# A change to a kernel

A Trainium2 kernel in raw Bass for eight cores. Each change is traced through the code before it is run; then its result is given, and at the end why.

## The inputs

From the reference program:

~~~python
kernel_name = 'mk_seq_preln_d1_jaxref_2048_41bc7e'
def setup_inputs(seed: int = 0):
    np.random.seed(seed)
    _w = jnp.asarray
    def _L0_attn_setup():
        import jax, jax.numpy as jnp
        import numpy as np
        B, S, DIM = (2, 2048, 2048)
        H, HD = (16, 128)
        WIN = 512
        ROPE_BASE = 10000.0
        INIT_STD = 0.02
        def _rope(x, cos, sin):
            x1 = x[..., 0::2]
            x2 = x[..., 1::2]
            c = cos[None, None]
            s = sin[None, None]
            r1 = x1 * c - x2 * s
            r2 = x1 * s + x2 * c
            return jnp.stack([r1, r2], axis=-1).reshape(x.shape)
        key = jax.random.key(seed)
        ks = jax.random.split(key, 5)
        x = jax.random.normal(ks[0], (B, S, DIM), dtype=jnp.float32)
        Wq = jax.random.normal(ks[1], (DIM, DIM), dtype=jnp.float32) * INIT_STD
        Wk = jax.random.normal(ks[2], (DIM, DIM), dtype=jnp.float32) * INIT_STD
        Wv = jax.random.normal(ks[3], (DIM, DIM), dtype=jnp.float32) * INIT_STD
        Wo = jax.random.normal(ks[4], (DIM, DIM), dtype=jnp.float32) * INIT_STD
        return {'x': x, 'Wq': Wq, 'Wk': Wk, 'Wv': Wv, 'Wo': Wo}
    _L0_attn_in = _L0_attn_setup()
    def _L0_ffn_setup():
        import jax, jax.numpy as jnp
        import numpy as np
        key = jax.random.key(seed)
        k1, k2, k3, k4, k5 = jax.random.split(key, 5)
        B, L, H, N = (2, 2048, 2048, 8192)
        x = jax.random.normal(k1, (B, L, H), dtype=jnp.float32)
        W0 = jax.random.normal(k2, (N, H), dtype=jnp.float32) * (1.0 / np.sqrt(H))
        bias0 = jax.random.normal(k3, (N,), dtype=jnp.float32) * 0.02
        W1 = jax.random.normal(k4, (H, N), dtype=jnp.float32) * (1.0 / np.sqrt(N))
        bias1 = jax.random.normal(k5, (H,), dtype=jnp.float32) * 0.02
        return {'x': x, 'W0': W0, 'bias0': bias0, 'W1': W1, 'bias1': bias1}
    _L0_ffn_in = _L0_ffn_setup()
    _d = {
        "L0_attn_x": _L0_attn_in["x"],
        "L0_attn_Wq": _L0_attn_in["Wq"],
        "L0_attn_Wk": _L0_attn_in["Wk"],
        "L0_attn_Wv": _L0_attn_in["Wv"],
        "L0_attn_Wo": _L0_attn_in["Wo"],
        "L0_ffn_W0": _L0_ffn_in["W0"],
        "L0_ffn_bias0": _L0_ffn_in["bias0"],
        "L0_ffn_W1": _L0_ffn_in["W1"],
        "L0_ffn_bias1": _L0_ffn_in["bias1"],
    }
    _x0 = _d["L0_attn_x"]
    _d["L0_attn_x"] = jax.random.normal(jax.random.fold_in(jax.random.key(seed), 1), (2, 8192, 2048), dtype=_x0.dtype)
    del _x0
    return _d
~~~

## The kernel

This version passes the check below. Parts that the changes do not touch are left out, as marked.

~~~python
import numpy as np
import ml_dtypes
from contextlib import ExitStack
import concourse.bass as bass
import concourse.mybir as mybir
from concourse.bass_utils import run_bass_kernel_spmd
F32 = mybir.dt.float32
BF16 = mybir.dt.bfloat16
AF = mybir.ActivationFunctionType
OP = mybir.AluOpType
BF = ml_dtypes.bfloat16
B, S, D, H, HD, WIN = 2, 8192, 2048, 16, 128, 512
TOWN = 2048
CTX = TOWN + WIN
DFF = 8192
SCALE = float(HD) ** -0.5
NEGM = -1.0e9
EPS = 1e-5
NU = 8
NT1 = CTX // 128
NT2 = TOWN // 128
NPROJ = 28 * NU
NITEM = NPROJ + 4 * NT2
NSTEP = 32 * NU
NGRP = NSTEP // 4
WR1 = 8
WR2 = 7
NKC, NVC, NQC = 6, 6, 4
# ... lines 29 to 39 left out
ITEMS = proj_items()
ITEM_AT = {it: k for k, it in enumerate(ITEMS)}
LAST_OF_BLOCK = {(u, b): max(k for k, it in enumerate(ITEMS[:NPROJ]) if it[1:3] == (u, b))
                 for u in range(NU) for b in range(5)}
ROPES = [k for k, it in enumerate(ITEMS) if it[0] in "KQ"]
# ... lines 45 to 49 left out
def step_of(i):
    u, r = divmod(i, 32)
    qb, r = divmod(r, 8)
    hh, qc = divmod(r, 4)
    return u, qb, hh, qc
def last_step(u, qb):
    return (u * 4 + qb) * 8 + 7
# ... lines 57 to 63 stand in the diff
        pos = 28 * u + 14 + r * 7 / 8
    return int(2 * pos)
def plan():
    at = {}
    for i in range(NSTEP):
# ... lines 69 to 118 stand in the diff
                ev.append(("T2", (w - 5) // 4, 0))
# ... lines 120 to 126 stand in the diff
    ev += [("F2", 1, fc) for fc in range(4)]
    return ev
PLAN = plan()
T_USE = {}
for _e in PLAN:
    if _e[0] in ("T", "T2"):
        T_USE[_e] = len(T_USE)
def evicted(k):
    if ITEMS[k][0] == "V":
        return "sVev", V_NO[k] + 1
    return "sDrel", DREL_NO[k] + 1
# ... lines 138 to 148 left out
    half, r = divmod(j, 128)
# ... lines 150 to 153 left out
    half, kind, a, q = ring2(j)
# ... lines 155 to 157 left out
def build_nc():
    nc = bass.Bass("TRN2", target_bir_lowering=False, dynamic_dma_scratch_size=16384)
    def dram_in(name, shape, dtype=F32):
        return nc.dram_tensor(name, shape, dtype, kind="ExternalInput").ap()
# ... lines 162 to 167 left out
    bias1_b = dram_in("bias1_b", [128, D])
# ... lines 169 to 172 left out
    y_sp = nc.dram_tensor("y_sp", [TOWN, D], F32, kind="Internal").ap()
# ... lines 174 to 176 left out
    def sb(name, cols, dtype, kb):
        return nc.alloc_sbuf_tensor_at(name, [128, cols], dtype, offset=base + int(kb * KB))
# ... lines 179 to 183 left out
    msk = sb("msk_s", 3200, BF16, 144)
    sneg = [sb(f"sneg{j}", 640, F32, 150.25 + 2.5 * j) for j in range(2)]
    pex = [sb(f"pex{j}", 640, BF16, 155.25 + 1.25 * j) for j in range(3)]
    pT = [sb(f"pT{j}", 3072, BF16, 159 + 5 * j) for j in range(2)]
    ost = [sb(f"ost{j}", 512, BF16, 169 + j) for j in range(2)]
    tab = [sb(f"tab{j}", 1024, F32, 172 + 4 * j) for j in range(2)]
    e2 = [sb(f"e2{j}", 512, F32, 180 + 2 * j) for j in range(2)]
# ... lines 191 to 194 left out
    lnb = [sb(f"lnb{j}", D, BF16, 160 + 4 * j) for j in range(2)]
    wo = [sb(f"wo{j}", 8192, BF16, 16 * j) for j in range(4)]
    oT = [sb("oT0", 8192, BF16, 188), sb("oT1", 8192, BF16, 64)]
    yt = [sb(f"yt{j}", D, F32, 80 + 8 * j) for j in range(3)]
    l2s = [sb(f"l2s{j}", D, BF16, 104 + 4 * j) for j in range(2)]
    ln2b = [sb(f"ln2b{j}", D, BF16, 172 + 4 * j) for j in range(2)]
# ... lines 201 to 208 stand in the diff
    stats = sb("stats", 48, F32, 204.5625)
    aggr = sb("aggr", 8, F32, 204.8125)
    nmean = sb("nmean", 4, F32, 204.875)
    rstdl = sb("rstdl", 4, F32, 204.9375)
    rstd = sb("rstd", 4, F32, 205)
    nmr = sb("nmr", 4, F32, 205.0625)
    mneg = sb("mneg", 8, F32, 205.125)
    sums = sb("sums", 8, F32, 205.1875)
    rec = sb("rec", 8, F32, 205.25)
# ... lines 218 to 243 stand in the diff
        with nc.Block() as blk:
            @blk.gpsimd
            def _(p):
                for j in range(6 * NU):
                    u, r = divmod(j, 6)
# ... lines 249 to 262 left out
                for fc in range(4):
                    p.wait_ge(sem["sP"], LAST_OF_BLOCK[(NU - 1, fc)] + 1)
                    for q in range(4):
                        p.dma_start(wo[fc][:, q * 2048:(q + 1) * 2048],
                                    wo_r[4 * fc + q, :, :]).then_inc(sem[f"sWo{fc}"], 16)
                p.wait_ge(sem["sO"], NGRP)
                for j in range(256):
                    half, kind, a, q = ring2(j)
                    if j >= WR2:
                        name, value = ring2_end(j - WR2)
                        p.wait_ge(sem[name], value)
                    src = w0_r[a, :, :] if kind == "w0" else w1_r[16 * a + q, :, :]
                    p.dma_start(wf[j % WR2][:], src).then_inc(sem[f"sWf{j % WR2}"], 16)
            @blk.sync
            def _(s):
# ... lines 278 to 282 left out
                        if n > 0:
                            s.wait_ge(sem[f"sOst{j}"], 16 * n)
# ... lines 285 to 300 stand in the diff
                        if t >= 4:
                            s.wait_ge(sem["sLn"], t - 3)
                        s.dma_start(xb[t % 4][:], x_ctx[t * 128:(t + 1) * 128, :]
                                    ).then_inc(sem[f"sX{t % 4}"], 16)
                    elif ev[0] == "TB":
                        n = ev[1]
                        if n >= 2:
                            uo, bo = divmod(n - 2, 5)
                            lastk = max(k for k in ROPES if k <= LAST_OF_BLOCK[(uo, bo)])
                            s.wait_ge(sem["sKQ"], ROPE_NO[lastk] + 1)
# ... lines 311 to 317 stand in the diff
                        gi = ev[1]
                        u, qb, hh, _q = step_of(4 * gi)
                        h = 2 * u + hh
                        s.wait_ge(sem["sOe"], gi + 1)
                        s.dma_start(o_sp[qb, :, h * 512:(h + 1) * 512], ost[gi % 2][:]
                                    ).then_inc(sem[f"sOst{gi % 2}"], 16)
# ... lines 324 to 327 left out
                    elif ev[0] == "P" and ev[2] == 0:
                        k = ev[1]
                        w = k - NPROJ
                        if w == -4:
                            s.wait_ge(sem["sP"], LAST_OF_BLOCK[(NU - 2, 4)] + 1)
                            s.dma_start(yt[0][:], x_ctx[WIN:WIN + 128, :]
                                        ).then_inc(sem["sXy0"], 16)
                        if w == -2:
                            s.wait_ge(sem["sP"], ITEM_AT[("K", NU - 1, 4, 1)] + 1)
# ... lines 337 to 342 stand in the diff
                        if w == 8:
                            ost_done(4 * (8 * (NU - 1)) // 4 + 3)
# ... lines 345 to 349 left out
                        if w == 34:
                            ost_done(NGRP - 1)
                            s.wait_ge(sem["sP"], NPROJ + 32)
                            s.dma_start(oT[1][:], o_sp[3, :, :]).then_inc(sem["sOT1"], 16)
                        if w == 46:
                            s.wait_ge(sem["sL2s0"], 16 * 4)
                            s.wait_ge(sem["sL2s1"], 16 * 4)
# ... lines 357 to 370 stand in the diff
                    elif ev[0] == "T2" and ev[2] == 1:
                        t = ev[1]
                        s.wait_ge(sem["sTc"], T_USE[("T2", t, 1)] + 1)
                        s.dma_start(l2_sp[t // 8, :, t % 8, :], l2s[t % 2][:]
                                    ).then_inc(sem[f"sL2s{t % 2}"], 16)
                    elif ev[0] == "F1":
                        if ev[1:] == (0, 60):
# ... lines 378 to 384 stand in the diff
                        if half == 0 and fc == 0:
                            s.wait_ge(sem["sL2s0"], 16 * 8)
                            s.wait_ge(sem["sL2s1"], 16 * 8)
                            s.wait_ge(sem["sF1"], 64)
                            s.dma_start(l2T[:].rearrange("p (t f) -> p t f", t=8), l2_sp[1, :, :, :]
                                        ).then_inc(sem["sL2ld"], 16)
                        for t in range(8):
                            ei = 32 * half + 8 * fc + t
# ... lines 393 to 403 stand in the diff
                for ev in PLAN:
                    if ev[0] == "LT":
                        t = ev[1]
                        tn.wait_ge(sem["sLn"], t + 1)
                        for r, done, name in ((0, "sLTa", "sLda"), (1, "sLTb", "sLdb")):
                            if t:
                                tn.wait_ge(sem[name], t)
                            for jj in range(8):
                                ic = 8 * r + jj
                                ins = tn.transpose(
                                    psS16[:, r * 1024 + jj * 128:r * 1024 + (jj + 1) * 128],
                                    lnb[t % 2][:, ic * 128:(ic + 1) * 128], idm[:])
                            ins.then_inc(sem[done], 1)
# ... lines 417 to 426 stand in the diff
                                    tn.wait_ge(sem["sLda"], 4 * (b + 1))
# ... lines 428 to 439 left out
                        if kind in "KQ":
                            w = wr[(6 * u + x + (4 if kind == "Q" else 0)) % WR1]
                            for i in range(8 * half, 8 * half + 8):
                                ins = tn.matmul(pb, w[:, i * 128:(i + 1) * 128],
                                                ln1T[b][:, i * 512:(i + 1) * 512],
# ... lines 445 to 452 stand in the diff
                                                            i * 512 + (tt + 1) * 128],
                                                w[:, (i % 8) * 256:(i % 8 + 1) * 256],
                                                start=(i == 0), stop=(i == 15))
                        else:
                            ob = oT[(u // 4) % 2]
                            for h in range(8 * half, 8 * half + 8):
                                ins = tn.matmul(pb, ob[:, h * 512 + (u % 4) * 128:
# ... lines 460 to 462 left out
                        if half == 1:
                            ins.then_inc(sem["sP"], 1)
                    elif ev[0] == "S":
                        i = ev[1]
                        u, qb, hh, qc = step_of(i)
# ... lines 468 to 492 stand in the diff
                        n = T_USE[ev]
                        tn.wait_ge(sem["sNrm"], i + 1)
                        if n:
                            tn.wait_ge(sem["sTc"], n)
                        for j in range(5):
                            ins = tn.transpose(psT16[:, j * 128:(j + 1) * 128],
                                               pex[i % 3][:, j * 128:(j + 1) * 128], idm[:])
                        ins.then_inc(sem["sT"], 1)
                    elif ev[0] == "O":
                        gi = ev[1]
                        u, qb, hh, _q = step_of(4 * gi)
                        tn.wait_ge(sem["sTc"], T_USE[("T", 4 * gi + 3)] + 1)
                        tn.wait_ge(sem["sVev"], V_NO[ITEM_AT[("V", u, qb + 1, 1)]] + 1)
                        if gi:
                            tn.wait_ge(sem["sOe"], gi)
                        for n, jc in enumerate((3, 4, 0, 1, 2, 5, 6, 7)):
                            lo, hi = max(0, jc - 4), min(3, jc)
                            vt = vc[(5 * u + qb + jc // 4) % NVC][
                                :, (jc % 4) * 256 + hh * 128:(jc % 4) * 256 + (hh + 1) * 128]
                            off = lo * 640 + (jc - lo) * 128
                            cnt = hi - lo + 1
                            if cnt == 1:
                                src = pT[gi % 2][:, off:off + 128]
# ... lines 516 to 522 stand in the diff
                        t, r = ev[1:]
                        n = T_USE[ev]
                        if r == 0:
                            tn.wait_ge(sem["sLa2"], t + 1)
                        tn.wait_ge(sem["sTc"], n)
                        for jj in range(8):
                            ic = 8 * r + jj
                            ins = tn.transpose(psT16[:, jj * 128:(jj + 1) * 128],
                                               ln2b[t % 2][:, ic * 128:(ic + 1) * 128], idm[:])
                        ins.then_inc(sem["sT"], 1)
                    elif ev[0] == "F1":
# ... lines 534 to 546 stand in the diff
                            tn.wait_ge(sem["sGel"], 64 * half + n - 1)
                        lv = l2T[:].rearrange("p (t i c) -> p t i c", t=8, i=16)
                        for i in range(16):
                            for c in range(2):
                                ins = tn.matmul(pp[:, c * 512:(c + 1) * 512],
# ... lines 552 to 554 left out
                        ins.then_inc(sem["sF1"], 1)
                    elif ev[0] == "F2":
                        half, fc = ev[1:]
# ... lines 558 to 560 left out
                        for t, n in F2_ORDER:
# ... lines 562 to 565 left out
                            if n == 0:
                                if fc:
                                    tn.wait_ge(sem["sFe"], 8 * fn - 8 + t + 1)
# ... lines 569 to 573 left out
                                    tn.wait_ge(sem["sFe"], 28 + t + 1)
# ... lines 575 to 579 left out
                            bk = (t + 4) % 8 if half == 0 else t
# ... lines 581 to 584 left out
                                ins.then_inc(sem["sF2"], 1)
                            elif t == 7 and n % 4 == 3 and 7 <= n < 56:
                                ins.then_inc(sem["sW1"], 1)
            @blk.scalar
            def _(sc):
                al = [0]
                def rstd_chain(t, done, src, dst, free):
# ... lines 592 to 604 left out
                    sc.wait_ge(sem["sAl"], al[0])
                    if free is not None:
                        sc.wait_ge(sem[free[0]], free[1])
                    return sc.activation(dst[:], src[:], AF.Identity, scale=rstd[:, j:j + 1],
                                         bias=nmr[:, j:j + 1])
                for ev in PLAN:
                    if ev[0] == "L":
                        t = ev[1]
                        ins = rstd_chain(t, ("sSt", t + 1), xb[t % 4], lnb[t % 2],
                                         ("sLTb", t - 1) if t >= 2 else None)
                        ins.then_inc(sem["sLn"], 1)
                    elif ev[0] == "LT":
                        t = ev[1]
                        sc.wait_ge(sem["sLTb"], t + 1)
                        dst = ln1T[t // 4][:].rearrange("p (i s) -> p i s", i=16)[
                            :, 8:16, (t % 4) * 128:(t % 4 + 1) * 128]
                        sc.copy(dst, psS16[:, 1024:2048].rearrange("p (i s) -> p i s", i=8)
                                ).then_inc(sem["sLdb"], 1)
# ... lines 623 to 629 stand in the diff
                        if kind in "KQ":
# ... lines 631 to 640 stand in the diff
                            if c >= NVC:
                                uo, bo = divmod(c - NVC, 5)
                                sc.wait_ge(sem["sO"], chunk_end(uo, bo) // 4 + 1)
                            sc.copy(vc[c % NVC][:, x * 512:(x + 1) * 512], pb
                                    ).then_inc(sem["sVev"], 1)
                    elif ev[0] == "E":
                        i = ev[1]
                        sc.wait_ge(sem["sTtr"], i + 1)
                        if i >= 3:
                            sc.wait_ge(sem["sT"], T_USE[("T", i - 3)] + 1)
                        sc.activation(pex[i % 3][:], sneg[i % 2][:], AF.Exp,
# ... lines 652 to 663 stand in the diff
                        ins = rstd_chain(t, ("sYs", t + 1), yt[t % 3], ln2b[t % 2], free)
                        ins.then_inc(sem["sLa2"], 1)
                    elif ev[0] == "F1":
                        half, n = ev[1:]
                        if half == 0 and n == 0:
                            sc.wait_ge(sem["sB0"], 16)
                        if half == 0 and n == 40:
                            for j in range(3):
                                sc.wait_ge(sem[f"sYst{j}"], 16 * ((NT2 - 1 - j) // 3 + 1))
# ... lines 673 to 691 stand in the diff
                        j = t % 4
                        v.wait_ge(sem[f"sX{j}"], 16 * (t // 4 + 1))
                        so = (t % 2) * 24
                        for q in range(4):
                            ins = v.bn_stats(stats[:, so + 6 * q:so + 6 * q + 6],
                                             xb[j][:, q * 512:(q + 1) * 512])
                        ins.then_inc(sem["sRec"], 1)
# ... lines 699 to 704 left out
                        v.tensor_scalar(nmean[:, j:j + 1], aggr[:, 2 * j:2 * j + 1], -1.0, None,
                                        OP.mult).then_inc(sem["sSt"], 1)
                    elif ev[0] == "LT":
# ... lines 708 to 711 left out
                        v.tensor_copy(dst, psS16[:, 0:1024].rearrange("p (i s) -> p i s", i=8)
                                      ).then_inc(sem["sLda"], 1)
# ... lines 714 to 720 stand in the diff
                            v.wait_ge(sem[f"sTab{n % 2}"], 16 * (n // 2 + 1))
                            v.wait_ge(sem["sE2"], r + 1)
                            v.tensor_tensor(tt1[r % 2][:], pb, tab[n % 2][:, 0:512], OP.mult
                                            ).then_inc(sem["sDrel"], 1)
                            v.tensor_tensor(tt2[r % 2][:], e2[r % 2][:], tab[n % 2][:, 512:1024],
                                            OP.mult).then_inc(sem["sRp"], 1)
# ... lines 727 to 738 left out
                            v.tensor_tensor(dst[:, x * 512:(x + 1) * 512], tt1[r % 2][:],
                                            tt2[r % 2][:], OP.add).then_inc(sem["sKQ"], 1)
                        elif kind == "Y":
                            t, fc = u, b
# ... lines 743 to 747 left out
                            v.tensor_tensor(yc, pb, yc, OP.add).then_inc(sem["sDrel"], 1)
                            v.wait_ge(sem["sDrel"], DREL_NO[k] + 1)
                            so = (t % 2) * 24
                            v.bn_stats(stats[:, so + 6 * fc:so + 6 * fc + 6], yc
                                       ).then_inc(sem["sYa"], 1)
                    elif ev[0] == "LA":
# ... lines 754 to 756 left out
                        v.wait_ge(sem["sYa"], 4 * t + 4)
                        v.bn_aggr(aggr[:, 2 * j:2 * j + 2], stats[:, so:so + 24]
                                  ).then_inc(sem["sRec"], 1)
                        nst[0] += 1
# ... lines 761 to 766 stand in the diff
                        if i == 0:
                            v.wait_ge(sem["sMsk"], 16)
                            v.wait_ge(sem["sLn"], NT1)
# ... lines 770 to 784 stand in the diff
                        i = ev[1]
# ... lines 786 to 788 left out
                        nst[0] += 1
# ... lines 790 to 803 stand in the diff
                            v.wait_ge(sem[f"sL2s{t % 2}"], 16 * (t // 2))
                        v.wait_ge(sem["sT"], T_USE[ev] + 1)
                        v.tensor_copy(l2s[t % 2][:, r * 1024:(r + 1) * 1024], psT16[:, 0:1024]
# ... lines 807 to 824 stand in the diff
    wq = np.asarray(inputs["L0_attn_Wq"], dtype=np.float32)
# ... lines 826 to 847 left out
    bias1_b = np.ascontiguousarray(np.broadcast_to(b1.reshape(1, D), (128, D)))
# ... lines 849 to 861 left out
        pos = np.maximum(np.arange(r0, r0 + CTX), 0).astype(np.float32)
# ... lines 863 to 872 left out
        for qc in range(4):
# ... lines 874 to 878 left out
        msk = np.concatenate(slabs, axis=1).astype(BF)
# ... lines 880 to 892 left out
~~~

## The check

Each version is built for the chip and then run in the instruction-level simulator with its race detector on. The run must end, and the outputs must be finite and agree with the reference within bounds. A version can fail by a data race, a semaphore race, a deadlock, NaN or inf, wrong values, a read of memory that it has not written, or a refusal by the build. The simulator fills memory that was never written with NaN and refuses most reads of bytes that still belong to an earlier tile. The race detector takes semaphore waits and drains, with what follows from them, as order. Queue order serves between TensorE's matmuls and transposes, except in the row-tile case below; on another engine it does not order a compute instruction's write after an earlier compute instruction's read, whatever the distance. It also counts as data races, when nothing orders them, two engines on one PSUM bank and 32-partition quadrant, reads included; two matmuls from different row tiles of one tiling mode into one bank and quadrant; and two Pool instructions in which different Q7 cores both read or both write the same 16 partitions, the cores being counted from each operand's start partition. A wait on an engine's compute instruction covers its earlier compute instructions. Most reads of SBUF or PSUM bytes last written under another tensor's name are refused, padding included.

## Change 1, to the kernel above

~~~diff
--- before.py
+++ after.py
@@ -57,7 +57,7 @@
 def step_slot(i):
     u, r = divmod(i, 32)
     if u == 0:
-        pos = 22 + r * 6 / 8
+        pos = 23 + r * 23 / 32
     elif u == 1:
         pos = 46 + r * 6 / 8
     else:
@@ -69,50 +69,55 @@
         h = step_slot(i)
         assert h not in at
         at[h] = i
+    drain = {step_slot(NSTEP - 1) + 2 * d: NSTEP - 1 + d for d in (1, 2, 3, 4)}
     lns = {}
     for t in range(4, NT1):
         b, j = divmod(t, 4)
-        h = 2 * (LAST_OF_BLOCK[(0, b - 2)] + 1 if b > 1 else 0) + (2 * j if b == 1 else 3 * j)
-        lns.setdefault(h, []).append(("L", t))
-        lns.setdefault(h + 2, []).append(("LT", t))
+        h = 2 * (LAST_OF_BLOCK[(0, b - 2)] + 1 if b > 1 else 0) + (2 * j + 2 if b == 1 else 3 * j + 2)
+        assert h not in lns
+        lns[h] = t
     ev = [("X", t) for t in range(4)] + [("TB", 0), ("TB", 1)]
     for t in range(4):
         ev += [("L", t), ("X", t + 4)]
         if t:
             ev.append(("LT", t - 1))
-    ev.append(("LT", 3))
+    ev += [("L", 4), ("X", 8), ("LT", 3), ("L", 5), ("X", 9)]
     blocks = {2 * LAST_OF_BLOCK[(u, b)] + 2: 5 * u + b for u in range(NU) for b in range(5)}
     wo_ready = {2 * LAST_OF_BLOCK[(NU - 1, b)] + 2: b for b in range(4)}
     for h in range(2 * NITEM):
         k, half = divmod(h, 2)
         i = at.get(h)
-        for what, t in lns.get(h, ()):
-            ev.append((what, t))
-            if what == "L" and t + 4 < NT1:
-                ev.append(("X", t + 4))
-            if t == NT1 - 1 and what == "LT":
-                ev.append(("MSK", 0))
-        if i is not None:
-            ev.append(("S", i))
         if not half and k:
             ev.append(("RA", k - 1))
         if i is not None:
-            ev.append(("E", i))
+            ev += [("S", i), ("E", i)]
         if not half and k:
             ev.append(("RD", k - 1))
             if ITEMS[k - 1][0] == "Y" and ITEMS[k - 1][2] == 3:
                 ev.append(("LA", ITEMS[k - 1][1]))
+            if ITEMS[k - 1][0] == "Y" and ITEMS[k - 1][2] == 0 and ITEMS[k - 1][1]:
+                ev.append(("YB", ITEMS[k - 1][1] - 1))
+        if h in lns:
+            t = lns[h]
+            ev.append(("LT", t))
+            if t + 2 < NT1:
+                ev.append(("L", t + 2))
+                if t + 6 < NT1:
+                    ev.append(("X", t + 6))
+            if t + 2 == NT1 - 1:
+                ev.append(("MSK", 0))
         if h in blocks and blocks[h] + 2 < 5 * NU:
             ev.append(("TB", blocks[h] + 2))
         ev.append(("P", k, half))
+        if i is None:
+            i = drain.get(h)
         if i is not None:
-            ev.append(("N", i))
-            if i:
-                ev.append(("T", i - 1))
-            if i >= 2 and (i - 2) % 4 == 3:
-                ev.append(("O", (i - 2) // 4))
-            if i == NSTEP - 1:
-                ev += [("T", i), ("O", NGRP - 1)]
+            if 1 <= i <= NSTEP:
+                ev.append(("N", i - 1))
+            if 2 <= i <= NSTEP + 1:
+                ev.append(("T", i - 2))
+            if i >= 3 and (i - 3) % 4 == 3:
+                ev.append(("O", (i - 3) // 4))
         if ITEMS[k][0] == "Y" and half:
             w = k - NPROJ
             if w % 4 == 1 and w >= 5:
@@ -120,7 +125,7 @@
             if w % 4 == 2 and w >= 6:
                 ev.append(("T2", (w - 6) // 4, 1))
     ev += [("RD", NITEM - 1), ("LA", NT2 - 1), ("F1", 0, 0), ("T2", NT2 - 1, 0),
-           ("F1", 0, 1), ("T2", NT2 - 1, 1)]
+           ("F1", 0, 1), ("T2", NT2 - 1, 1), ("YB", NT2 - 1)]
     ev += [("F1", 0, n) for n in range(2, 64)]
     ev += [("F2", 0, fc) for fc in range(4)]
     ev += [("F1", 1, n) for n in range(64)]
@@ -201,8 +206,8 @@
     wf = [sb(f"wf{j}", 2048, BF16, 112 + 4 * j) for j in range(WR2)]
     l2T = sb("l2T", 8 * 2048, BF16, 140)
     g = [sb(f"g{n}", 1024, BF16, 2 * n if n < 56 else 188 + 2 * (n - 56)) for n in range(64)]
-    b1c = [sb(f"b1c{j}", 512, F32, 172 + 2 * j) for j in range(2)]
-    yb = [sb(f"yb{j}", 512, F32, 176 + 2 * j) for j in range(6)]
+    b1t = sb("b1t", D, F32, 180)
+    yb = [sb(f"yb{j}", 512, F32, 172 + 2 * j) for j in range(8)]
     idm = sb("idm_s", 128, BF16, 204)
     bias0 = sb("bias0_s", 64, F32, 204.25)
     eps_t = sb("eps_t", 1, F32, 204.5)
@@ -218,26 +223,33 @@
     ctx = ExitStack()
     with ctx:
         e = ctx.enter_context
-        psA = e(nc.psum_tensor("psA", [128, 1024], F32))
-        psB = e(nc.psum_tensor("psB", [128, 1024], F32))
-        psS = e(nc.psum_tensor("psS", [128, 1024], F32))
-        psTO = e(nc.psum_tensor("psTO", [128, 1024], F32))
-        pairs = [psA, psB, psS, psTO]
-        psS16 = psS.bitcast(BF16)
-        psT16 = psTO.bitcast(BF16)
+        with (nc.psum_tensor("psP", [128, 1536], F32) as psP,
+              nc.psum_tensor("psT", [128, 512], F32) as psT,
+              nc.psum_tensor("psS", [128, 1536], F32) as psS,
+              nc.psum_tensor("psO", [128, 512], F32) as psO):
+            psS16 = psS.bitcast(BF16)
+            psT16 = psT.bitcast(BF16)
+        wide = [e(nc.psum_tensor(f"psW{j}", [128, 1024], F32)) for j in range(4)]
         def bank(n):
-            return pairs[n // 2][:, (n % 2) * 512:(n % 2) * 512 + 512]
+            return wide[n // 2][:, (n % 2) * 512:(n % 2) * 512 + 512]
+        def pbank(k):
+            return psP[:, (k % 3) * 512:(k % 3) * 512 + 512]
+        def score(i):
+            c0 = 0 if i % 2 == 0 else 896
+            return psS[:, c0:c0 + 640]
+        def pieces(i, n0):
+            cuts = sorted({0, n0, 512 if i % 2 == 0 else 128, 640})
+            return list(zip(cuts[:-1], cuts[1:]))
         names = (["sIdm", "sB0", "sMsk", "sSt", "sAl", "sLn", "sLTa", "sLTb", "sLda", "sLdb",
                   "sP", "sVev", "sDrel", "sE2", "sRp", "sKQ", "sS", "sMka", "sTtr", "sE", "sRec",
                   "sNrm", "sT", "sTc", "sO", "sOe", "sYa", "sYs", "sLa2", "sF1", "sGel",
-                  "sF2", "sW1", "sFe", "sBd", "sL2ld"]
+                  "sF2", "sW1", "sFe", "sB1", "sYadd", "sL2ld"]
                  + [f"sX{j}" for j in range(4)] + [f"sTab{j}" for j in range(2)]
                  + [f"sWr{j}" for j in range(WR1)] + [f"sWf{j}" for j in range(WR2)]
                  + [f"sWo{j}" for j in range(4)] + [f"sOst{j}" for j in range(2)]
                  + [f"sOT{j}" for j in range(2)] + [f"sXy{j}" for j in range(3)]
                  + [f"sYst{j}" for j in range(3)] + [f"sL2s{j}" for j in range(2)]
-                 + [f"sB1c{j}" for j in range(2)] + [f"sYb{j}" for j in range(6)]
-                 + [f"sOut{j}" for j in range(6)])
+                 + [f"sYb{j}" for j in range(8)] + [f"sOut{j}" for j in range(8)])
         sem = {n: e(nc.semaphore(n)) for n in names}
         def chunk_end(u, b):
             return last_step(u, min(b, 3))
@@ -285,16 +297,11 @@
                 def load_yb(ei):
                     half, r = divmod(ei, 32)
                     fc, t = divmod(r, 8)
-                    if t == 0:
-                        if 4 * half + fc >= 2:
-                            s.wait_ge(sem["sBd"], 8 * (4 * half + fc - 1))
-                        s.dma_start(b1c[fc % 2][:], bias1_b[:, fc * 512:(fc + 1) * 512]
-                                    ).then_inc(sem[f"sB1c{fc % 2}"], 16)
-                    if ei >= 6:
-                        s.wait_ge(sem[f"sOut{ei % 6}"], 16 * (ei // 6))
+                    if ei >= 8:
+                        s.wait_ge(sem[f"sOut{t}"], 16 * (ei // 8))
                     row = (half * 8 + t) * 128
-                    s.dma_start(yb[ei % 6][:], y_sp[row:row + 128, fc * 512:(fc + 1) * 512]
-                                ).then_inc(sem[f"sYb{ei % 6}"], 16)
+                    s.dma_start(yb[t][:], y_sp[row:row + 128, fc * 512:(fc + 1) * 512]
+                                ).then_inc(sem[f"sYb{t}"], 16)
                 for ev in PLAN:
                     if ev[0] == "X":
                         t = ev[1]
@@ -311,7 +318,7 @@
                         s.dma_start(tab[n % 2][:], tab_in[n % 5, :, :]
                                     ).then_inc(sem[f"sTab{n % 2}"], 16)
                     elif ev[0] == "MSK":
-                        s.wait_ge(sem["sLn"], NT1)
+                        s.wait_ge(sem["sLn"], NT1 - 1)
                         s.dma_start(msk[:], msk_in).then_inc(sem["sMsk"], 16)
                         s.dma_start(bias0[:], bias0_t).then_inc(sem["sB0"], 16)
                     elif ev[0] == "O":
@@ -337,6 +344,8 @@
                             s.dma_start(yt[1][:], x_ctx[WIN + 128:WIN + 256, :]
                                         ).then_inc(sem["sXy1"], 16)
                         if w == 1:
+                            s.wait_ge(sem["sKQ"], len(ROPES))
+                            s.dma_start(b1t[:], bias1_b).then_inc(sem["sB1"], 16)
                             s.wait_ge(sem["sP"], NPROJ)
                             s.dma_start(yt[2][:], x_ctx[WIN + 256:WIN + 384, :]
                                         ).then_inc(sem["sXy2"], 16)
@@ -357,14 +366,13 @@
                             s.wait_ge(sem["sO"], NGRP)
                             s.dma_start(l2T[:].rearrange("p (t f) -> p t f", t=8), l2_sp[0, :, :, :]
                                         ).then_inc(sem["sL2ld"], 16)
-                    elif ev[0] == "LA":
-                        t = ev[1]
-                        s.wait_ge(sem["sYa"], 4 * t + 4)
+                    elif ev[0] == "YB":
+                        t = ev[1]
+                        s.wait_ge(sem["sYadd"], t + 1)
                         s.dma_start(y_sp[t * 128:(t + 1) * 128, :], yt[t % 3][:]
                                     ).then_inc(sem[f"sYst{t % 3}"], 16)
                         tn = t + 2
                         if 3 <= tn < NT2:
-                            s.wait_ge(sem["sLa2"], tn - 2)
                             s.wait_ge(sem[f"sYst{tn % 3}"], 16 * (tn // 3))
                             s.dma_start(yt[tn % 3][:], x_ctx[WIN + tn * 128:WIN + (tn + 1) * 128, :]
                                         ).then_inc(sem[f"sXy{tn % 3}"], 16)
@@ -378,7 +386,7 @@
                             s.wait_ge(sem["sTc"], len(T_USE))
                             for j in range(3):
                                 s.wait_ge(sem[f"sYst{j}"], 16 * ((NT2 - 1 - j) // 3 + 1))
-                            for ei in range(4):
+                            for ei in range(8):
                                 load_yb(ei)
                     elif ev[0] == "F2":
                         half, fc = ev[1:]
@@ -393,11 +401,12 @@
                             row = (half * 8 + t) * 128
                             s.wait_ge(sem["sFe"], ei + 1)
                             s.dma_start(out[row:row + 128, fc * 512:(fc + 1) * 512],
-                                        yb[ei % 6][:]).then_inc(sem[f"sOut{ei % 6}"], 16)
-                            if ei + 4 < 64:
-                                load_yb(ei + 4)
-                for j in range(6):
-                    s.wait_ge(sem[f"sOut{j}"], 16 * ((63 - j) // 6 + 1))
+                                        yb[t][:]).then_inc(sem[f"sOut{t}"], 16)
+                        if 4 * half + fc < 7:
+                            for t in range(8):
+                                load_yb(32 * half + 8 * fc + 8 + t)
+                for t in range(8):
+                    s.wait_ge(sem[f"sOut{t}"], 16 * 8)
             @blk.tensor
             def _(tn):
                 tn.wait_ge(sem["sIdm"], 16)
@@ -417,10 +426,10 @@
                     elif ev[0] == "P":
                         k, half = ev[1:]
                         kind, u, b, x = ITEMS[k]
-                        pb = bank(k % 4)
+                        pb = pbank(k)
                         if half == 0:
-                            if k >= 4:
-                                name, value = evicted(k - 4)
+                            if k >= 3:
+                                name, value = evicted(k - 3)
                                 tn.wait_ge(sem[name], value)
                             if kind in "KVQ":
                                 if u == 0 and kind == "K" and x == 0:
@@ -445,8 +454,7 @@
                                                 start=(i == 0), stop=(i == 15))
                         elif kind == "V":
                             tt = 2 * x + half
-                            pv = pairs[(k % 4) // 2][:, (k % 2) * 512 + half * 256:
-                                                     (k % 2) * 512 + half * 256 + 256]
+                            pv = psP[:, (k % 3) * 512 + half * 256:(k % 3) * 512 + half * 256 + 256]
                             for i in range(16):
                                 w = wr[(6 * u + 2 + i // 8) % WR1]
                                 ins = tn.matmul(pv, ln1T[b][:, i * 512 + tt * 128:
@@ -468,25 +476,20 @@
                         if hh == 0 and qc == 0:
                             lastk = ITEM_AT[("Q", u, qb + 1, 1)]
                             tn.wait_ge(sem["sKQ"], ROPE_NO[lastk] + 1)
-                        if i:
-                            tn.wait_ge(sem["sTtr"], i)
+                        if i >= 2:
+                            tn.wait_ge(sem["sTtr"], i - 1)
                         else:
                             tn.wait_ge(sem["sLda"], NT1)
                             tn.wait_ge(sem["sLdb"], NT1)
                         qt = qc_[(4 * u + qb) % NQC][:, hh * 512 + qc * 128:hh * 512 + (qc + 1) * 128]
                         k0 = kc[(5 * u + qb) % NKC]
                         k1 = kc[(5 * u + qb + 1) % NKC]
+                        ps = score(i)
                         n0 = 512 - qc * 128
-                        ins = tn.matmul(psS[:, 0:n0], qt,
-                                        k0[:, hh * 512 + qc * 128:hh * 512 + 512],
-                                        start=True, stop=True)
-                        if qc:
-                            ins = tn.matmul(psS[:, n0:512], qt,
-                                            k1[:, hh * 512:hh * 512 + qc * 128],
+                        for lo, hi in pieces(i, n0):
+                            kt, c0 = (k0, hh * 512 + qc * 128) if lo < n0 else (k1, hh * 512 - n0)
+                            ins = tn.matmul(ps[:, lo:hi], qt, kt[:, c0 + lo:c0 + hi],
                                             start=True, stop=True)
-                        ins = tn.matmul(psS[:, 512:640], qt,
-                                        k1[:, hh * 512 + qc * 128:hh * 512 + (qc + 1) * 128],
-                                        start=True, stop=True)
                         ins.then_inc(sem["sS"], 1)
                     elif ev[0] == "T":
                         i = ev[1]
@@ -516,7 +519,7 @@
                             else:
                                 src = pT[gi % 2][:, off:off + cnt * 512].rearrange(
                                     "p (q c) -> p q c", c=512)[:, :, 0:128]
-                            ins = tn.matmul(psTO[:, 512 + lo * 128:512 + (hi + 1) * 128], vt, src,
+                            ins = tn.matmul(psO[:, lo * 128:(hi + 1) * 128], vt, src,
                                             start=(n == 0), stop=(n == 7))
                         ins.then_inc(sem["sO"], 1)
                     elif ev[0] == "T2":
@@ -534,13 +537,15 @@
                         half, n = ev[1:]
                         j = 128 * half + n
                         tn.wait_ge(sem[f"sWf{j % WR2}"], 16 * (j // WR2 + 1))
-                        pp = pairs[2 * half + n % 2]
+                        pp = wide[2 * half + n % 2]
                         if n == 0:
                             tn.wait_ge(sem["sL2ld"], 16 * (half + 1))
-                        if half == 0 and n < 2:
-                            for k in range(NITEM - 4 + 2 * n, NITEM - 2 + 2 * n):
+                        if half == 0 and n == 0:
+                            for k in range(NITEM - 3, NITEM):
                                 name, value = evicted(k)
                                 tn.wait_ge(sem[name], value)
+                        elif half == 0 and n == 1:
+                            tn.wait_ge(sem["sTc"], T_USE[("T2", NT2 - 1, 0)] + 1)
                         elif half == 1 and n < 2:
                             tn.wait_ge(sem["sFe"], 24 + 2 * n + 2)
                         else:
@@ -623,7 +628,7 @@
                     elif ev[0] == "RA":
                         k = ev[1]
                         kind, u, b, x = ITEMS[k]
-                        pb = bank(k % 4)
+                        pb = pbank(k)
                         if kind == "Y":
                             continue
                         sc.wait_ge(sem["sP"], k + 1)
@@ -631,10 +636,9 @@
                             r = ROPE_NO[k]
                             if r >= 2:
                                 sc.wait_ge(sem["sRp"], r - 1)
-                            pr = pairs[(k % 4) // 2]
-                            c0 = (k % 2) * 512
-                            sc.copy(e2[r % 2][0:64, :], pr[64:128, c0:c0 + 512])
-                            sc.copy(e2[r % 2][64:128, :], pr[0:64, c0:c0 + 512]
+                            c0 = (k % 3) * 512
+                            sc.copy(e2[r % 2][0:64, :], psP[64:128, c0:c0 + 512])
+                            sc.copy(e2[r % 2][64:128, :], psP[0:64, c0:c0 + 512]
                                     ).then_inc(sem["sE2"], 1)
                         else:
                             c = 5 * u + b
@@ -652,12 +656,20 @@
                                       bias=mneg[:, i % 8:i % 8 + 1], scale=-1.0,
                                       accum_out=sums[:, i % 8:i % 8 + 1]
                                       ).then_inc(sem["sE"], 1)
+                    elif ev[0] == "T":
+                        i = ev[1]
+                        gi, qc = divmod(i, 4)
+                        if gi >= 2 and qc == 0:
+                            sc.wait_ge(sem["sO"], gi - 1)
+                        sc.wait_ge(sem["sT"], T_USE[ev] + 1)
+                        sc.copy(pT[gi % 2][:, qc * 640:(qc + 1) * 640], psT16[:, 0:640]
+                                ).then_inc(sem["sTc"], 1)
                     elif ev[0] == "O":
                         gi = ev[1]
                         sc.wait_ge(sem["sO"], gi + 1)
                         if gi >= 2:
                             sc.wait_ge(sem[f"sOst{gi % 2}"], 16 * (gi // 2))
-                        sc.copy(ost[gi % 2][:], psTO[:, 512:1024]).then_inc(sem["sOe"], 1)
+                        sc.copy(ost[gi % 2][:], psO[:]).then_inc(sem["sOe"], 1)
                     elif ev[0] == "LA":
                         t = ev[1]
                         free = ("sT", T_USE[("T2", t - 2, 1)] + 1) if t >= 2 else None
@@ -673,19 +685,12 @@
                             for j in range(2):
                                 sc.wait_ge(sem[f"sL2s{j}"], 16 * 8)
                         sc.wait_ge(sem["sF1"], 64 * half + n + 1)
-                        sc.activation(g[n][:], pairs[2 * half + n % 2][:], AF.Gelu,
+                        sc.activation(g[n][:], wide[2 * half + n % 2][:], AF.Gelu,
                                       bias=bias0[:, n:n + 1]).then_inc(sem["sGel"], 1)
             @blk.vector
             def _(v):
                 v.memset(eps_t[:], EPS)
                 nst = [0]
-                def b1_add(ei):
-                    half, r = divmod(ei, 32)
-                    fc = r // 8
-                    v.wait_ge(sem[f"sYb{ei % 6}"], 16 * (ei // 6 + 1))
-                    v.wait_ge(sem[f"sB1c{fc % 2}"], 16 * (2 * half + fc // 2 + 1))
-                    v.tensor_tensor(yb[ei % 6][:], yb[ei % 6][:], b1c[fc % 2][:], OP.add
-                                    ).then_inc(sem["sBd"], 1)
                 for ev in PLAN:
                     if ev[0] == "L":
                         t = ev[1]
@@ -714,7 +719,7 @@
                     elif ev[0] == "RD":
                         k = ev[1]
                         kind, u, b, x = ITEMS[k]
-                        pb = bank(k % 4)
+                        pb = pbank(k)
                         if kind in "KQ":
                             r = ROPE_NO[k]
                             n = 5 * u + b
@@ -761,6 +766,13 @@
                         v.wait_ge(sem["sRec"], nst[0])
                         v.tensor_scalar(nmean[:, j:j + 1], aggr[:, 2 * j:2 * j + 1], -1.0, None,
                                         OP.mult).then_inc(sem["sYs"], 1)
+                    elif ev[0] == "YB":
+                        t = ev[1]
+                        if t == 0:
+                            v.wait_ge(sem["sB1"], 16)
+                        v.wait_ge(sem["sLa2"], t + 1)
+                        v.tensor_tensor(yt[t % 3][:], yt[t % 3][:], b1t[:], OP.add
+                                        ).then_inc(sem["sYadd"], 1)
                     elif ev[0] == "S":
                         i = ev[1]
                         u, qb, hh, qc = step_of(i)
@@ -770,15 +782,18 @@
                         if i >= 2:
                             v.wait_ge(sem["sE"], i - 1)
                         v.wait_ge(sem["sS"], i + 1)
+                        ps = score(i)
                         if qb == 0:
                             slab = 640 * (qc + 1)
-                            sc_, mk_ = psS[:, 0:640], msk[:, slab:slab + 640]
+                            sc_, mk_ = ps, msk[:, slab:slab + 640]
                         else:
-                            sc_ = psS[:].rearrange("p (h c) -> p h c", h=2)[:, :, 0:128]
+                            c0 = 384 * (i % 2)
+                            sc_ = psS[:].rearrange("p (h c) -> p h c", h=3)[
+                                :, i % 2:i % 2 + 2, c0:c0 + 128]
                             mk_ = msk[:, 0:1024].rearrange("p (h c) -> p h c", h=2)[:, :, 0:128]
                         v.tensor_tensor(sc_, sc_, mk_, OP.add).then_inc(sem["sMka"], 1)
                         v.wait_ge(sem["sMka"], i + 1)
-                        v.tensor_scalar(sneg[i % 2][:], psS[:, 0:640], -SCALE, 3.0e38,
+                        v.tensor_scalar(sneg[i % 2][:], ps, -SCALE, 3.0e38,
                                         OP.mult, OP.min, accum_out=mneg[:, i % 8:i % 8 + 1]
                                         ).then_inc(sem["sTtr"], 1)
                     elif ev[0] == "N":
@@ -790,14 +805,6 @@
                         v.wait_ge(sem["sRec"], nst[0])
                         v.tensor_scalar(pex[i % 3][:], pex[i % 3][:], rec[:, c:c + 1], None,
                                         OP.mult).then_inc(sem["sNrm"], 1)
-                    elif ev[0] == "T":
-                        i = ev[1]
-                        gi, qc = divmod(i, 4)
-                        if gi >= 2 and qc == 0:
-                            v.wait_ge(sem["sO"], gi - 1)
-                        v.wait_ge(sem["sT"], T_USE[ev] + 1)
-                        v.tensor_copy(pT[gi % 2][:, qc * 640:(qc + 1) * 640], psT16[:, 0:640]
-                                      ).then_inc(sem["sTc"], 1)
                     elif ev[0] == "T2":
                         t, r = ev[1:]
                         if r == 0 and t >= 2:
@@ -807,18 +814,13 @@
                                       ).then_inc(sem["sTc"], 1)
                     elif ev[0] == "F2":
                         half, fc = ev[1:]
-                        if half == 0 and fc == 0:
-                            for ei in range(3):
-                                b1_add(ei)
                         for t in range(8):
                             ei = 32 * half + 8 * fc + t
                             bk = (t + 4) % 8 if half == 0 else t
-                            v.wait_ge(sem["sBd"], ei + 1)
+                            v.wait_ge(sem[f"sYb{t}"], 16 * (ei // 8 + 1))
                             v.wait_ge(sem["sF2"], ei + 1)
-                            v.tensor_tensor(yb[ei % 6][:], bank(bk), yb[ei % 6][:], OP.add
+                            v.tensor_tensor(yb[t][:], bank(bk), yb[t][:], OP.add
                                             ).then_inc(sem["sFe"], 1)
-                            if ei + 3 < 64:
-                                b1_add(ei + 3)
     return nc
 def _host_prep(inputs):
     x = np.asarray(inputs["L0_attn_x"], dtype=np.float32)
~~~

### Trace

**Step 1. The hunks, in order.**
- `step_slot`: unit 0's steps start at 23 and are spread by 23/32.
- `plan`: `drain` added; LT/L/X rearranged; RA moves before S; N, T and O lag one, two and three steps behind S; new `YB` events.
- SBUF: `b1c` goes; `b1t` (8 KiB at 180) appears; `yb` becomes eight slots at 172 to 188.
- PSUM: `psP` (3 banks), `psT` (1), `psS` (3), `psO` (1), then four `psW` over the same space; `pbank`, `score`, `pieces`.
- Semaphores: `sBd`, `sB1c` go; `sB1`, `sYadd` come; `sYb` and `sOut` become eight each.
- sync: `load_yb`, MSK, `b1t` load, YB store, out stores.
- tensor: `pbank`, `evicted(k - 3)`, S waits `sTtr >= i - 1`, pieces, `psO`, F1 on `wide`.
- scalar: `psP` copies; takes over the T copy; O reads `psO`; gelu reads `wide`.
- vector: `b1_add` goes; `YB` add; S uses `score(i)`; T copy removed; F2 uses `yb[t]`.

**Step 2. Schedule numbers.** For u = 0, slot = int(46 + 1.4375 r): S(0) at 46, S(1) at 47, S(2) at 48, S(16) at 69, S(31) at 90. Unit 1 starts at 92, so the `assert h not in at` holds at this seam. Taking blocks in order with four items in block 0 and six in the next ones, LT(4) to LT(7) land at 2, 4, 6, 8, LT(8) at 10, and LT(19) at 43, before S(0) at 46. `proj_items` is left out, so these LT positions are conditional.

**Step 3. PSUM map.** A bank is 512 fp32 columns. `psP` takes banks 0 to 2, `psT` bank 3, `psS` banks 4 to 6, `psO` bank 7: eight exactly. The with-block closes and `wide[0..3]` takes 0-1, 2-3, 4-5, 6-7 if the allocator reuses freed space in order, which it must, since no ninth bank exists. Capacity closes.

**Step 4. Score regions.** Even i: `psS` columns 0 to 639, that is all of bank 4 and columns 0-127 of bank 5. Odd i: columns 896 to 1535, that is the last 128 columns of bank 5 and all of bank 6. The pieces for odd i, qc = 1, n0 = 384 are 0-128, 128-384, 384-640; none crosses a bank. For even i, qc = 2, n0 = 256: 0-256, 256-512, 512-640. Legal. The masked view with h = 3 for odd i gives 896-1023 and 1408-1535, the first and last 128 of the score; correct. The columns are disjoint, but both parities use bank 5.

**Step 5. Does anything keep TensorE out of bank 5 while VectorE works on the previous score?** PE at S(i) waits `tn.wait_ge(sem["sTtr"], i - 1)` for i >= 2, which proves steps 0 to i-2 finished, not i-1. For i = 1 the branch is `else`: only `sLda` and `sLdb` at NT1, already met at S(0). VectorE at S(0) waits `sMsk`, `sLn` and `sS >= 1`, then adds the mask over `ps`, all 640 columns here (qb = 0), and then reads `ps` in the `tensor_scalar`. Both touch bank 5. PE at S(1) writes piece 0-128 into bank 5, columns 896-1023, all 128 partitions.

**Step 6. Could another PE wait between S(0) and S(1) give the order?** The events at h = 46 after S(0) are RD(22), P(23, 0), and no T or O, since i = 0 adds none of N, T, O. P(23, 0) waits on the eviction of item 20. VectorE evicts by RD(20), at h = 42, ahead of S(0) in its queue; a V item is evicted by ScalarE in RA(20), also ahead of E(0). Neither covers VectorE's S(0). Other waits of P are for `wr` slots or the LN transposes, made by DMAs or by earlier L/LT work; some P wait lines are left out. h = 47 is an odd half with no RA, RD or eviction wait. So S(1) follows with nothing printed that orders it behind VectorE's S(0).

**Step 7. A middle trip.** At i = 10, PE's S(10) asks for `sTtr >= 9`, steps 0 to 8. T(7), traced on PE after S(9), waits `sNrm >= 8`; VectorE's N(7) precedes its S(9). It also waits for the copy of T(6), which ScalarE issues after E(8), and E(8) waits `sTtr >= 9`: steps 0 to 8 again. VectorE's S(9) stays free against PE's S(10). The Trainium skill's PSUM page says that a TensorE write against a VectorE read or write in the same bank and quadrant collides even at disjoint columns. The finding recurs at nearly every step.

**Step 8. psT against `wide[1]`.** The plan's tail is F1(0,0), T2(15,0), F1(0,1), T2(15,1). F1(0,1) waits for the T2(15,0) copy, then writes `wide[1]`, banks 2 and 3. T2(15,1) then needs only `sTc >= n`, already met, and its eight transposes fill `psT16` 0-1024, all of bank 3. Nothing waits on `sGel` first. ScalarE's gelu of n = 1 waits `sF1 >= 2` and reads `wide[1]`, so its bank 3 half is unordered with the transposes and may hold ln2 data under another name. A second fault, much later: a race, with a refused read or wrong values behind it.

**Step 9. SBUF reuse.** `b1t` at 180-188 lies over `e2`; its load waits `sKQ` at `len(ROPES)`, after every rope add. `yb[4..7]` lie on `b1t`; `load_yb` runs after all `sYst` waits, which follow every `sYadd`. `yb[0..3]` lie on `ln2b`, covered by `sTc >= len(T_USE)`. These close.

**Step 10. YB and the yt ring.** YB(t) waits `sLa2 >= t + 1`, so the add comes after ScalarE's read of `yt`; the store waits `sYadd`; the refill waits `sYst`. Taking over the removed `sLa2` wait, this chain holds.

**Step 11. psP with three slots and the moved T copy.** P(k) waits on the eviction of k-3, the same `k % 3` bank, so neighbours are in different banks. ScalarE's T copy in bank 3 is gated by `sT` and acknowledged by `sTc`. For F1(0,0), the last three items are checked for eviction. No hang appears: VectorE's S(i) needs only PE's S(i), and PE's S(i+2) needs VectorE's S(i).

**Step 12. Weighing.** The bank 5 overlap between neighbouring scores is met first, from S(0) and S(1), on no printed order at all, and repeats through the attention phase. The bank 3 overlap in the FFN start comes later and is also a race at heart. Values could survive the first, since the columns are disjoint, but the detector counts the shared bank. The forecast is a data race on PSUM.

Verdict before the run: it fails with a data race (chance of passing: 4 in 100).

### Result

The version failed with a data race.

~~~text
PsumBankConflict: PSUM bank conflict (core 0): DVE READ(psS) and the earlier PE WRITE(psS) both use PSUM bank 5, partitions 0-31, and nothing orders them: the earlier instruction is PE instruction #827 and engine DVE is only synchronized with PE instructions through #818.
Prior Instruction I-2382 :  PE Matmult out=[dt.float32@psS_set+896:[[1536, 128], [1, 128]]] in=[dt.bfloat16@kc0_56_set+128:[[1024, 128], [1, 128]], dt.bfloat16@qc0_68_set+128:[[1024, 128], [1, 128]]] start_tensor_calc=True stop_tensor_calc=True tile_size=(128, 128) tile_position=(0, 0) 
Current Instruction I-23834 : DVE TensorTensor out=[dt.float32@psS_set:[[1536, 128], [1, 640]]] in=[dt.float32@psS_set:[[1536, 128], [1, 640]], dt.bfloat16@msk_s_72_set+640:[[3200, 128], [1, 640]]] op=AluOpType.add  update:S[sMka]++1
~~~

## Trying a fix

Step 5 found it: DVE I-23834 is S(0)'s mask add over columns 0 to 639, PE I-2382 is S(1)'s piece at column 896, both bank 5. PE must wait `sTtr >= i` before its bank 5 piece, now issued last. Step 8's bank 3 overlap is mended too.

~~~diff
--- before.py
+++ after.py
@@ -126,6 +126,6 @@
                 ev.append(("T2", (w - 6) // 4, 1))
     ev += [("RD", NITEM - 1), ("LA", NT2 - 1), ("F1", 0, 0), ("T2", NT2 - 1, 0),
-           ("F1", 0, 1), ("T2", NT2 - 1, 1), ("YB", NT2 - 1)]
-    ev += [("F1", 0, n) for n in range(2, 64)]
+           ("T2", NT2 - 1, 1), ("YB", NT2 - 1)]
+    ev += [("F1", 0, n) for n in range(1, 64)]
     ev += [("F2", 0, fc) for fc in range(4)]
     ev += [("F1", 1, n) for n in range(64)]
@@ -487,5 +487,10 @@
                         ps = score(i)
                         n0 = 512 - qc * 128
-                        for lo, hi in pieces(i, n0):
+                        cuts = pieces(i, n0)
+                        if i % 2:
+                            cuts = cuts[1:] + cuts[:1]
+                        for lo, hi in cuts:
+                            if i and (lo, hi) == cuts[-1]:
+                                tn.wait_ge(sem["sTtr"], i)
                             kt, c0 = (k0, hh * 512 + qc * 128) if lo < n0 else (k1, hh * 512 - n0)
                             ins = tn.matmul(ps[:, lo:hi], qt, kt[:, c0 + lo:c0 + hi],
@@ -546,5 +551,5 @@
                                 tn.wait_ge(sem[name], value)
                         elif half == 0 and n == 1:
-                            tn.wait_ge(sem["sTc"], T_USE[("T2", NT2 - 1, 0)] + 1)
+                            tn.wait_ge(sem["sTc"], T_USE[("T2", NT2 - 1, 1)] + 1)
                         elif half == 1 and n < 2:
                             tn.wait_ge(sem["sFe"], 24 + 2 * n + 2)
~~~

Each score keeps its own bank for all but 128 columns, written ahead; only the bank 5 piece waits for the previous score's reads. That wait names an earlier plan event, so no cycle arises. `F1(0,1)` now follows the last T2 copy, so bank 3 changes owner once. The pieces still cover 640 columns and the last one carries `sS`. The risk is a further fault behind left-out lines, such as ring waits that met the old lag of O. Chance of passing: 80 in 100.

The patched version passed the check.

The run confirms that the patched version passes the check; it was not run on a chip. The patch cures both overlaps: the own-bank pieces may still run a step ahead. It gives up running ahead in bank 5, and running `F1(0,1)` ahead of T2(15,1). "PE must wait" holds only while neighbouring scores share a bank. No run tested the bank 3 hunks alone: their need is read from the code, not shown by a run. Another place to mend bank 3, also untested, is a wait for `sGel` at 2 before T2(15,1), with a wait for that T2's copy before `F1(0,3)`.

## Why change 1 failed

The deciding rule, bank and quadrant rather than address, stands in the check and in the Trainium skill's PSUM page. Before the change, `if i: tn.wait_ge(sem["sTtr"], i)` made each score wait for the previous step's add and scaling. That page measures TensorE writes against VectorE accesses as errors with wrong or dropped data, so a run on the chip would be harmed if the two overlap in time.

The trace in hindsight. Steps 4 to 6 decided it.

Step 6 is false in "The events at h = 46 after S(0) are RD(22), P(23, 0)": `ev += [("S", i), ("E", i)]` puts E(0) first; PE has no work in it. Step 11 is false in "VectorE's S(i) needs only PE's S(i)": from i = 2 it also waits `sE` at i - 1, and S(0) waits `sMsk` and `sLn`.

Step 8's second fault holds in the code, though no run reported it: T2(15, 1) could overwrite bank 3 before the gelu read it. The patched version puts F1(0, 1) behind that T2 and its copy. Step 3's "in order, which it must" claims too much: eight banks force the reuse of freed space, not its order, and step 8 rests on that order. Step 2's LT slots rest on the left-out `proj_items`. Bank 5 in the message agrees with step 3's placing of `psS`.

To carry over. When a PSUM score buffer is split into two alternating halves and the producer's wait is loosened by one step, compute the banks of each half: where both halves touch one bank in the same 32-partition quadrant, disjoint columns do not help, and the accesses of the two engines there still need an order, such as the old wait before the piece that falls in that bank.
